# Synchronising the Vector engine's use of the broadcast rows and padding mask in a hand-synchronised AdaLN transformer block

A Trainium2 kernel in raw Bass, reviewed for correctness before it was run.

## The reference

~~~python
import numpy as np
import jax
import jax.numpy as jnp
def _softmax(x, axis=-1):
    return jax.nn.softmax(x, axis=axis)
def _gelu(x):
    return jax.nn.gelu(x, approximate=True)
def _silu(x):
    return jax.nn.silu(x)
def _sigmoid(x):
    return jax.nn.sigmoid(x)
def _layernorm(x, axis=-1, eps=1e-05):
    m = jnp.mean(x, axis=axis, keepdims=True)
    v = jnp.var(x, axis=axis, keepdims=True)
    return (x - m) / jnp.sqrt(v + eps)
def _scatter_add(tgt, idx, src, axis=0):
    return tgt.at[idx].add(src)
def _segment_sum(src, seg, n):
    return jax.ops.segment_sum(src, seg, n)
kernel_name = 'mk_cond_seq_d1_seqx_r4_7d0102'
def setup_inputs(seed: int=0):
    np.random.seed(seed)
    _w = jnp.asarray
    def _rec_inputs():
        import jax
        import jax.numpy as jnp
        _rk = jax.random.key(seed)
        x = -0.0002928 + 1 * jax.random.normal(jax.random.fold_in(_rk, 1), (16, 256, 256), jnp.float32)
        _lenS = 256 - jax.random.randint(jax.random.fold_in(_rk, 7), (16,), 0, max(1, 256 // 4) + 1, jnp.int32)
        _lenS2 = 256 - jax.random.randint(jax.random.fold_in(_rk, 8), (16,), 0, max(1, 256 // 4) + 1, jnp.int32)
        fside_SxS_0 = -1.39391e-07 + 0.0999914 * jax.random.normal(jax.random.fold_in(_rk, 12), (256, 256), jnp.float32)
        cond_1024 = 0.00786388 + 1.0143 * jax.random.normal(jax.random.fold_in(_rk, 13), (16, 256), jnp.float32)
        _validS = jnp.arange(256)[None, :] < _lenS[:, None]
        _validS2 = jnp.arange(256)[None, :] < _lenS2[:, None]
        _causal = jnp.tril(jnp.ones((256, 256), dtype=bool))
        mask_SxS_ff0 = jnp.where(jnp.ones((256, 256), dtype=bool), 0.0, -1000000000.0).astype(jnp.float32)
        mask_BxS_bf0 = jnp.logical_not(jnp.ones((16, 256), dtype=bool))
        return (x, fside_SxS_0, cond_1024, mask_SxS_ff0, mask_BxS_bf0)
    x, fside_SxS_0, cond_1024, mask_SxS_ff0, mask_BxS_bf0 = _rec_inputs()
    def _L0_cond_setup():
        import jax, jax.numpy as jnp
        import numpy as np
        NUM_HEADS = 16
        LN_EPS = 1e-05
        def _linear(x, W, b):
            return x @ W + b
        def _adaln(x, c, Wss, bss):
            mu = jnp.mean(x, axis=-1, keepdims=True)
            var = jnp.mean((x - mu) ** 2, axis=-1, keepdims=True)
            h = (x - mu) * jax.lax.rsqrt(var + LN_EPS)
            ss = _linear(jax.nn.silu(c), Wss, bss)
            s, sh = jnp.split(ss, 2, axis=-1)
            return (1.0 + s)[:, None, :] * h + sh[:, None, :]
        key = jax.random.key(seed)
        ks = jax.random.split(key, 16)
        B, L, H = (2, 512, 256)
        Dff = 4 * H
        sc = 0.02
        inp = {'x': jax.random.normal(ks[0], (B, L, H), jnp.float32), 'attn_mask': jnp.zeros((L, L), jnp.float32), 'attn_bias': jax.random.normal(ks[1], (L, L), jnp.float32) * 0.1, 't_vec': jax.random.normal(ks[2], (B, H), jnp.float32), 'key_padding_mask': jnp.zeros((B, L), jnp.bool_), 'Wqkv': jax.random.normal(ks[3], (H, 3 * H), jnp.float32) * sc, 'bqkv': jnp.zeros((3 * H,), jnp.float32), 'Wproj': jax.random.normal(ks[4], (H, H), jnp.float32) * sc, 'bproj': jnp.zeros((H,), jnp.float32), 'Wss1': jax.random.normal(ks[5], (H, 2 * H), jnp.float32) * sc, 'bss1': jnp.zeros((2 * H,), jnp.float32), 'Wss2': jax.random.normal(ks[6], (H, 2 * H), jnp.float32) * sc, 'bss2': jnp.zeros((2 * H,), jnp.float32), 'Wmlp1': jax.random.normal(ks[7], (H, Dff), jnp.float32) * sc, 'bmlp1': jnp.zeros((Dff,), jnp.float32), 'Wmlp2': jax.random.normal(ks[8], (Dff, H), jnp.float32) * sc, 'bmlp2': jnp.zeros((H,), jnp.float32)}
        return inp
    _L0_cond_all = _L0_cond_setup()
    _L0_cond_in = {k: v for k, v in _L0_cond_all.items() if k in ('Wqkv', 'bqkv', 'Wproj', 'bproj', 'Wss1', 'bss1', 'Wss2', 'bss2', 'Wmlp1', 'bmlp1', 'Wmlp2', 'bmlp2')}
    del _L0_cond_all
    return {'x': x, 'fside_SxS_0': fside_SxS_0, 'cond_1024': cond_1024, 'mask_SxS_ff0': mask_SxS_ff0, 'mask_BxS_bf0': mask_BxS_bf0, 'L0_cond_Wqkv': _L0_cond_in['Wqkv'], 'L0_cond_bqkv': _L0_cond_in['bqkv'], 'L0_cond_Wproj': _L0_cond_in['Wproj'], 'L0_cond_bproj': _L0_cond_in['bproj'], 'L0_cond_Wss1': _L0_cond_in['Wss1'], 'L0_cond_bss1': _L0_cond_in['bss1'], 'L0_cond_Wss2': _L0_cond_in['Wss2'], 'L0_cond_bss2': _L0_cond_in['bss2'], 'L0_cond_Wmlp1': _L0_cond_in['Wmlp1'], 'L0_cond_bmlp1': _L0_cond_in['bmlp1'], 'L0_cond_Wmlp2': _L0_cond_in['Wmlp2'], 'L0_cond_bmlp2': _L0_cond_in['bmlp2']}
def reference(x, fside_SxS_0, cond_1024, mask_SxS_ff0, mask_BxS_bf0, L0_cond_Wqkv, L0_cond_bqkv, L0_cond_Wproj, L0_cond_bproj, L0_cond_Wss1, L0_cond_bss1, L0_cond_Wss2, L0_cond_bss2, L0_cond_Wmlp1, L0_cond_bmlp1, L0_cond_Wmlp2, L0_cond_bmlp2):
    import jax
    import jax.numpy as jnp
    def _L0_cond_ref(x, attn_mask, attn_bias, t_vec, key_padding_mask, Wqkv, bqkv, Wproj, bproj, Wss1, bss1, Wss2, bss2, Wmlp1, bmlp1, Wmlp2, bmlp2):
        import jax, jax.numpy as jnp
        import numpy as np
        NUM_HEADS = 16
        LN_EPS = 1e-05
        def _linear(x, W, b):
            return x @ W + b
        def _adaln(x, c, Wss, bss):
            mu = jnp.mean(x, axis=-1, keepdims=True)
            var = jnp.mean((x - mu) ** 2, axis=-1, keepdims=True)
            h = (x - mu) * jax.lax.rsqrt(var + LN_EPS)
            ss = _linear(jax.nn.silu(c), Wss, bss)
            s, sh = jnp.split(ss, 2, axis=-1)
            return (1.0 + s)[:, None, :] * h + sh[:, None, :]
        B, L, H = x.shape
        nh = NUM_HEADS
        hd = H // nh
        h = _adaln(x, t_vec, Wss1, bss1)
        qkv = _linear(h, Wqkv, bqkv).reshape(B, L, 3, nh, hd)
        q = qkv[:, :, 0].transpose(0, 2, 1, 3)
        k = qkv[:, :, 1].transpose(0, 2, 1, 3)
        v = qkv[:, :, 2].transpose(0, 2, 1, 3)
        scores = jnp.einsum('bhqd,bhkd->bhqk', q, k) / jnp.sqrt(jnp.asarray(hd, x.dtype))
        scores = scores + attn_mask + attn_bias
        big_neg = jnp.finfo(scores.dtype).min
        scores = jnp.where(key_padding_mask[:, None, None, :], big_neg, scores)
        w = jax.nn.softmax(scores, axis=-1)
        attn_out = jnp.einsum('bhqk,bhkd->bhqd', w, v)
        attn_out = attn_out.transpose(0, 2, 1, 3).reshape(B, L, H)
        x = x + _linear(attn_out, Wproj, bproj)
        h2 = _adaln(x, t_vec, Wss2, bss2)
        m = _linear(jax.nn.gelu(_linear(h2, Wmlp1, bmlp1), approximate=False), Wmlp2, bmlp2)
        return x + m
    x = _L0_cond_ref(x, mask_SxS_ff0, fside_SxS_0, cond_1024, mask_BxS_bf0, L0_cond_Wqkv, L0_cond_bqkv, L0_cond_Wproj, L0_cond_bproj, L0_cond_Wss1, L0_cond_bss1, L0_cond_Wss2, L0_cond_bss2, L0_cond_Wmlp1, L0_cond_bmlp1, L0_cond_Wmlp2, L0_cond_bmlp2)
    return x
_drawn_inputs = setup_inputs
def setup_inputs(seed=0):
    import zlib
    import numpy as np
    out = dict(_drawn_inputs(seed))
    spreads = {'mask_SxS_ff0': (0.0, 2.0),
     'L0_cond_bqkv': (0.0, 0.1),
     'L0_cond_bproj': (0.0, 0.1),
     'L0_cond_bss1': (0.0, 0.798),
     'L0_cond_bss2': (0.0, 0.505),
     'L0_cond_bmlp1': (0.0, 0.1),
     'L0_cond_bmlp2': (0.0, 0.1)}
    factors = {'fside_SxS_0': 40.811, 'L0_cond_Wss1': 2.867}
    for name, (base, spread) in spreads.items():
        noise = np.random.default_rng([zlib.crc32(name.encode()), seed]).standard_normal(out[name].shape)
        drawn = base * np.exp(spread * noise) if base else spread * noise
        out[name] = jnp.asarray(drawn.astype(out[name].dtype))
    for name, factor in factors.items():
        out[name] = (out[name] * factor).astype(out[name].dtype)
    return out
~~~

## The kernel before

This version failed with a data race:

~~~text
RaceCondition: Single-core race (core 0)
READ(pad_keys) without proper synchronization with prior op WRITE(pad_keys) that updates ld_cols to 64, but this READ only waited on ld_cols >= 0. The prior op is SDMA packets on HWDGE queue of Activation (qActDynamicHW) engines 0,1,2,3,4,5,6,7,8,9,10,11,12,13,14,15 (#7 on engine 0).
Prior Instruction I-893 : ACT DMACopy out=[dt.uint8@pad_keys_set:[[4096, 128], [1, 4096]]] in=[dt.uint8@in_mask_BxS_bf0_dram_set:[[0, 128], [1, 4096]]] queue=qActDynamicHW mode=Copy oob_is_err=True cce_op=AluOpType.bypass single_packet=False ant_dge_precooked=True  update:S[ld_cols]+=16
Current Instruction I-1393 : DVE TensorScalarPtr wait:S[base_ready]>=1 out=[dt.float32@bias_set:[[512, 128], [1, 512]]] in=[dt.uint8@pad_keys_set:[[4096, 128], [0, 2], [1, 256]], -340282346638528860000000000000000000000, dt.float32@base_bias_set:[[512, 128], [1, 512]]] op0=AluOpType.mult reverse0=False op1=AluOpType.add reverse1=False apply_transpose=False is_tensor_scalar_addr=False is_scalar_tensor_tensor=True is_tensor_tensor_scan=False negate_second_output=False  update:S[bias_ready]++1
~~~

~~~python
from contextlib import ExitStack
import concourse.bass as bass
from concourse import mybir
F32 = mybir.dt.float32
F32R = mybir.dt.float32r
U8 = mybir.dt.uint8
ALU = mybir.AluOpType
ACT = mybir.ActivationFunctionType
P = 128
LN_EPS = 1e-5
FLT_MAX = 3.4028234663852886e38
def wait(eng, sem, value):
    if isinstance(value, int) and value <= 0:
        return
    eng.wait_ge(sem, value)
def build_block(nc, x, attn_bias, cond, attn_mask, key_padding, w_qkv, b_qkv, w_proj, b_proj,
                w_ss1, b_ss1, w_ss2, b_ss2, w_mlp1, b_mlp1, w_mlp2, b_mlp2, out):
    B, S, H = x.shape
    NH = 16
    D = H // NH
    DFF = w_mlp1.shape[1]
    TT = S // P
    CT = H // P
    FT = DFF // P
    PAIRS = NH // 2
    GROUPS = NH // 4
    UNITS = PAIRS * 2
    ROWS = 96
    STACK_DMAS = 20
    SCALE = float(D) ** -0.5
    assert (S, H, D, TT, CT, FT) == (256, 256, 16, 2, 2, 8)
    with ExitStack() as ctx:
        def sb(name, shape, dt=F32):
            return ctx.enter_context(nc.sbuf_tensor(name, shape, dt))
        def bank(name):
            return ctx.enter_context(nc.psum_tensor(name, [P, 2, S], F32))
        def sem(name):
            return ctx.enter_context(nc.semaphore(name))
        tokens = sb("tokens", [P, B, TT, H])
        wqkv_hi = sb("wqkv_hi", [P, CT, 3 * H], F32R)
        wqkv_lo = sb("wqkv_lo", [P, CT, 3 * H], F32R)
        wproj_hi = sb("wproj_hi", [P, CT, H], F32R)
        wproj_lo = sb("wproj_lo", [P, CT, H], F32R)
        w1_hi = sb("w1_hi", [P, CT, DFF], F32R)
        w1_lo = sb("w1_lo", [P, CT, DFF], F32R)
        w2_hi = sb("w2_hi", [P, FT, H], F32R)
        w2_lo = sb("w2_lo", [P, FT, H], F32R)
        ident = sb("ident", [P, P])
        mod = sb("mod", [P, 8, B])
        bias_cols = sb("bias_cols", [P, 20])
        b_qk_col, b_ss_col, b_1_col = bias_cols[:, 0:4], bias_cols[:, 4:12], bias_cols[:, 12:20]
        b_v_row = sb("b_v_row", [P, H])
        b_proj_row = sb("b_proj_row", [P, H])
        b_2_row = sb("b_2_row", [P, H])
        pad_keys = sb("pad_keys", [P, B, S], U8)
        base_bias = sb("base_bias", [P, TT, S])
        bias = sb("bias", [P, TT, S])
        ln_st = sb("ln_st", [P, TT, 6])
        ln_mv = sb("ln_mv", [P, TT, 2])
        ln_ve = sb("ln_ve", [P, TT])
        ln_rs = sb("ln_rs", [P, TT])
        minus_half = sb("minus_half", [P, TT])
        xhat = sb("xhat", [P, TT, H])
        hT = sb("hT", [P, CT, S])
        hT_hi = sb("hT_hi", [P, CT, S], F32R)
        hT_lo = sb("hT_lo", [P, CT, S], F32R)
        qk_hi = sb("qk_hi", [P, 4, S], F32R)
        qk_lo = sb("qk_lo", [P, 4, S], F32R)
        stack = sb("stack", [ROWS, 2, NH, S], F32R)
        v_next = sb("v_next", [P, TT, H])
        v_ones = sb("v_ones", [P, TT, NH, 32])
        shifted = sb("shifted", [P, 8, 2, S])
        row_max = sb("row_max", [P, UNITS, 2])
        probs_t = sb("probs_t", [P, 8, 2, S])
        attn_t = sb("attn_t", [P, GROUPS, S])
        inv_sum = sb("inv_sum", [P, TT, NH])
        attn = sb("attn", [P, TT, NH, D])
        attnT_hi = sb("attnT_hi", [P, CT, S], F32R)
        attnT_lo = sb("attnT_lo", [P, CT, S], F32R)
        gelu = shifted[:, 0:4].rearrange("p a b c -> p (a b) c")
        gelu_hi = sb("gelu_hi", [P, FT, S], F32R)
        gelu_lo = sb("gelu_lo", [P, FT, S], F32R)
        result = sb("result", [P, TT, H])
        bias_rows = attn_t[0:20, 3, 0:P]
        cnd, cnd_e, cnd_r = (attn_t[0:B, n] for n in range(3))
        siluT = sb("siluT", [P, CT, B])
        w1_raw = probs_t[:, 0:4].rearrange("p a b c -> p (a b c)").rearrange("p (t n) -> p t n", t=CT)
        w2_raw = probs_t[:, 4:8].rearrange("p a b c -> p (a b c)").rearrange("p (t n) -> p t n", t=FT)
        wss_raw = shifted[:, 0:4].rearrange("p a b c -> p (a b c)").rearrange("p (l t n) -> p l t n", l=2, t=CT)
        wqkv_raw = shifted[:, 4:7].rearrange("p a b c -> p (a b c)").rearrange("p (t n) -> p t n", t=CT)
        wproj_raw = shifted[:, 7].rearrange("p b c -> p (b c)").rearrange("p (t n) -> p t n", t=CT)
        scores_ps = [bank("scores_ps0"), bank("scores_ps1")]
        trans_ps = [bank("trans_ps0"), bank("trans_ps1")]
        attn_ps = [bank("attn_ps0"), bank("attn_ps1")]
        job_x = bank("job_x")
        job_y = bank("job_y")
        ld_cond, ld_wss, ld_qkv, ld_proj, ld_w1, ld_w2 = (sem(n) for n in (
            "ld_cond", "ld_wss", "ld_qkv", "ld_proj", "ld_w1", "ld_w2"))
        ld_rows, ld_cols, ld_bias, x_loaded = (sem(n) for n in (
            "ld_rows", "ld_cols", "ld_bias", "x_loaded"))
        cols_transposed, cols_ready = sem("cols_transposed"), sem("cols_ready")
        stack_zeroed, half_ready = sem("stack_zeroed"), sem("half_ready")
        ident_zero, ident_ready, consts_ready = sem("ident_zero"), sem("ident_ready"), sem("consts_ready")
        cond_exp, cond_chain, silu_ready = sem("cond_exp"), sem("cond_chain"), sem("silu_ready")
        silu_transposed, siluT_ready, mod_products, mod_sum, mod_ready = (sem(n) for n in (
            "silu_transposed", "siluT_ready", "mod_products", "mod_sum", "mod_ready"))
        wq_scaled, wqkv_rounded, wqkv_split = sem("wq_scaled"), sem("wqkv_rounded"), sem("wqkv_split")
        w_rounded, w_split = sem("w_rounded"), sem("w_split")
        base_ready, bias_ready, bq_scaled = sem("base_ready"), sem("bias_ready"), sem("bq_scaled")
        ln_stats, ln_moments, ln_var_eps, ln_rstd, xhat_ready = (sem(n) for n in (
            "ln_stats", "ln_moments", "ln_var_eps", "ln_rstd", "xhat_ready"))
        x_transposed, h_modulated, h_rounded, h_split = (sem(n) for n in (
            "x_transposed", "h_modulated", "h_rounded", "h_split"))
        q_products, k_products, v_products = sem("q_products"), sem("k_products"), sem("v_products")
        q_rounded, k_rounded, q_split, k_split = (sem(n) for n in (
            "q_rounded", "k_rounded", "q_split", "k_split"))
        v_evacuated, v_installed = sem("v_evacuated"), sem("v_installed")
        stack_loaded = [sem(f"stack_loaded{g}") for g in range(GROUPS)]
        scores_ready, maxed, shift_done, transposed, exp_done, attended = (sem(n) for n in (
            "scores_ready", "maxed", "shift_done", "transposed", "exp_done", "attended"))
        attn_evacuated, o_transposed, sums_inverted, normalized = (sem(n) for n in (
            "attn_evacuated", "o_transposed", "sums_inverted", "normalized"))
        n_transposed, n_rounded, n_split = sem("n_transposed"), sem("n_rounded"), sem("n_split")
        proj_products, x_biased, x1_ready, x1_biased = (sem(n) for n in (
            "proj_products", "x_biased", "x1_ready", "x1_biased"))
        up_products, gelu_ready, gelu_rounded, gelu_split = (sem(n) for n in (
            "up_products", "gelu_ready", "gelu_rounded", "gelu_split"))
        down_products, result_ready, stored = sem("down_products"), sem("result_ready"), sem("stored")
        block = ctx.enter_context(nc.Block())
        @block.sync
        def _(sp):
            sp.dma_start(cnd, cond).then_inc(ld_cond, 16)
            x_view = x.rearrange("b (t p) c -> p b t c", p=P)
            out_view = out.rearrange("b (t p) c -> p b t c", p=P)
            def load_x(b):
                wait(sp, x_loaded, 16 * b)
                sp.nop(nofuse=True)
                sp.dma_start(tokens[:, bass.ds(b, 1)], x_view[:, bass.ds(b, 1)]).then_inc(x_loaded, 16)
            load_x(0)
            sp.dma_start(wqkv_raw, w_qkv.rearrange("(t p) n -> p t n", p=P)).then_inc(ld_qkv, 16)
            load_x(1)
            for layer, w in ((0, w_ss1), (1, w_ss2)):
                sp.dma_start(wss_raw[:, layer], w.rearrange("(t p) n -> p t n", p=P)).then_inc(ld_wss, 16)
            for t in range(TT):
                sp.dma_start(base_bias[:, t], attn_bias[t * P:(t + 1) * P, :]).then_inc(ld_bias, 16)
                sp.dma_start(bias[:, t], attn_mask[t * P:(t + 1) * P, :]).then_inc(ld_bias, 16)
            load_x(2)
            sp.dma_start(wproj_raw, w_proj.rearrange("(t p) n -> p t n", p=P)).then_inc(ld_proj, 16)
            sp.dma_start(w1_raw, w_mlp1.rearrange("(t p) n -> p t n", p=P)).then_inc(ld_w1, 16)
            sp.dma_start(w2_raw, w_mlp2.rearrange("(t p) n -> p t n", p=P)).then_inc(ld_w2, 16)
            def load_stack(b, g):
                for h in range(4 * g, 4 * g + 4):
                    rows = slice(D * (h % 8), D * (h % 8) + D)
                    tile = h // 8
                    for dst, src in (
                            (stack[0:D, :, h], qk_hi[rows, tile::2]),
                            (stack[D:2 * D, 0, h], qk_hi[rows, tile]),
                            (stack[D:2 * D, 1, h], qk_lo[rows, 2 + tile]),
                            (stack[2 * D:3 * D, 0, h], qk_lo[rows, tile]),
                            (stack[2 * D:3 * D, 1, h], qk_hi[rows, 2 + tile])):
                        sp.dma_start(dst.bitcast(F32), src.bitcast(F32)).then_inc(stack_loaded[g], 16)
            def next_stack(b):
                sp.wait_ge(q_split, 2 * b + 2)
                sp.wait_ge(k_split, 2 * b + 2)
                for g in range(GROUPS):
                    wait(sp, scores_ready, UNITS * (b - 1) + 4 * g + 4 if not (isinstance(b, int) and b == 0) else 0)
                    load_stack(b, g)
            sp.wait_ge(stack_zeroed, 1)
            next_stack(0)
            next_stack(1)
            load_x(3)
            with sp.Fori(1, B - 3) as b:
                next_stack(b + 1)
                load_x(b + 3)
            next_stack(B - 2)
            next_stack(B - 1)
            with sp.Fori(0, B) as c:
                sp.wait_ge(result_ready, c + 1)
                sp.nop(nofuse=True)
                sp.dma_start(out_view[:, bass.ds(c, 1)], result[:].rearrange("p (o t) c -> p o t c", o=1)).then_inc(stored, 16)
                sp.wait_ge(stored, 16 * c + 16)
                sp.nop(nofuse=True)
        @block.gpsimd
        def _(pool):
            pool.memset(ident[:], 0.0).then_inc(ident_zero, 1)
            pool.wait_ge(ident_zero, 1)
            pool.affine_select(out=ident[:], in_=ident[:], compare_op=ALU.not_equal, fill=1.0, base=0,
                               pattern=[[-1, P]], channel_multiplier=1).then_inc(ident_ready, 1)
            pool.memset(minus_half[:], -0.5).then_inc(half_ready, 1)
            pool.memset(stack[:].bitcast(F32), 0.0).then_inc(stack_zeroed, 1)
            pool.wait_ge(half_ready, 1)
            def rstd(i):
                pool.wait_ge(ln_var_eps, i + 1)
                wait(pool, xhat_ready, 2 * i)
                pool.tensor_tensor(ln_rs[:], ln_ve[:], minus_half[:], ALU.pow).then_inc(ln_rstd, 1)
            rstd(0)
            rstd(1)
            for n, (raw, hi, lo) in enumerate(((wproj_raw, wproj_hi, wproj_lo), (w1_raw, w1_hi, w1_lo),
                                               (w2_raw, w2_hi, w2_lo))):
                pool.wait_ge(w_rounded, n + 1)
                pool.tensor_tensor(lo[:], raw, hi[:].bitcast(F32), ALU.subtract).then_inc(w_split, 1)
            def add_b_proj(b):
                pool.wait_ge(xhat_ready, 2 * b + 2)
                xb = tokens[:, bass.ds(b, 1)].rearrange("p o t c -> p (o t) c")
                pool.tensor_tensor(xb, xb, b_proj_row[:].unsqueeze(1).to_broadcast([P, TT, H]),
                                   ALU.add).then_inc(x_biased, 1)
            def shift_unit(b, u):
                pool.wait_ge(maxed, 2 * (UNITS * b + u) + 2)
                s = shifted[:, u % 8]
                pool.tensor_tensor(s, s, row_max[:, u, :].unsqueeze(2).to_broadcast([P, 2, S]),
                                   ALU.subtract).then_inc(shift_done, 1)
            pool.wait_ge(ld_cols, 16 * 4)
            add_b_proj(0)
            add_b_proj(1)
            def batch(b, has_next2=True):
                for u in range(UNITS):
                    shift_unit(b, u)
                    if u == 3 and has_next2:
                        rstd(b + 2)
                    if u == 9 and has_next2:
                        add_b_proj(b + 2)
            batch(0)
            with pool.Fori(1, B - 2) as b:
                batch(b)
            batch(B - 2, False)
            batch(B - 1, False)
            rstd(B)
            rstd(B + 1)
            def add_b_2(c):
                pool.wait_ge(xhat_ready, 2 * (B + c) + 2)
                xb = tokens[:, bass.ds(c, 1)].rearrange("p o t c -> p (o t) c")
                pool.tensor_tensor(xb, xb, b_2_row[:].unsqueeze(1).to_broadcast([P, TT, H]),
                                   ALU.add).then_inc(x1_biased, 1)
            with pool.Fori(0, B - 2) as c:
                add_b_2(c)
                rstd(B + c + 2)
            add_b_2(B - 2)
            add_b_2(B - 1)
        @block.scalar
        def _(act):
            for r0, n, src in ((0, 4, b_qkv[0:2 * H]), (4, 4, b_ss1), (8, 4, b_ss2), (12, FT, b_mlp1)):
                act.dma_start(bias_rows[r0:r0 + n], src.rearrange("(t p) -> t p", p=P)).then_inc(ld_rows, 16)
            for row, src in ((b_v_row, b_qkv[2 * H:3 * H]), (b_proj_row, b_proj), (b_2_row, b_mlp2)):
                act.dma_start(row[:], src.rearrange("(o n) -> o n", o=1).to_broadcast([P, H])).then_inc(ld_cols, 16)
            act.dma_start(pad_keys[:], key_padding.rearrange("(o b) n -> o b n", o=1).to_broadcast([P, B, S])).then_inc(ld_cols, 16)
            act.wait_ge(ld_cond, 16)
            act.activation(cnd_e, cnd, ACT.Exp, scale=-1.0).then_inc(cond_exp, 1)
            for raw, hi, ld in ((wproj_raw, wproj_hi, ld_proj), (w1_raw, w1_hi, ld_w1), (w2_raw, w2_hi, ld_w2)):
                act.wait_ge(ld, 16)
                act.activation(hi[:], raw, ACT.Copy).then_inc(w_rounded, 1)
            def modulate(i, b, layer, free):
                act.wait_ge(x_transposed, i + 1)
                wait(act, h_split, i)
                for t in range(CT):
                    act.activation(hT[:, t], job_y[:, t], ACT.Identity,
                                   scale=mod[:, 4 * layer + t, bass.ds(b, 1)],
                                   bias=mod[:, 4 * layer + CT + t, bass.ds(b, 1)]).then_inc(h_modulated, 1)
            def round_q(b):
                act.wait_ge(q_products, b + 1)
                for g in range(GROUPS):
                    wait(act, stack_loaded[g], 16 * STACK_DMAS * b)
                for t in range(2):
                    act.activation(qk_hi[:, t], job_x[:, t], ACT.Identity,
                                   bias=b_qk_col[:, t:t + 1]).then_inc(q_rounded, 1)
            def round_k(b):
                act.wait_ge(k_products, b + 1)
                for t in range(2):
                    act.activation(qk_hi[:, 2 + t], job_y[:, t], ACT.Identity,
                                   bias=b_qk_col[:, 2 + t:3 + t]).then_inc(k_rounded, 1)
            def exp_unit(b, p, kt):
                n = UNITS * b + 2 * p + kt
                act.wait_ge(transposed, n + 1)
                if kt == 0:
                    wait(act, attended, GROUPS * b + p // 2 - 1)
                act.activation(probs_t[:, 2 * (p % 4) + kt], trans_ps[kt][:], ACT.Exp).then_inc(exp_done, 1)
            def evacuate_attn(b, j):
                act.wait_ge(attended, GROUPS * b + 2 * j + 2)
                wait(act, o_transposed, 2 * b)
                act.activation(attn_t[:, 2 * j:2 * j + 2], attn_ps[j][:], ACT.Copy).then_inc(attn_evacuated, 1)
            def round_attn(b):
                act.wait_ge(n_transposed, b + 1)
                wait(act, proj_products, b)
                act.activation(attnT_hi[:], job_x[:], ACT.Copy).then_inc(n_rounded, 1)
            act.wait_ge(mod_ready, 1)
            act.wait_ge(ld_cols, 16 * 4)
            act.wait_ge(bq_scaled, 1)
            modulate(0, 0, 0, None)
            round_q(0)
            round_k(0)
            act.wait_ge(v_products, 1)
            modulate(1, 1, 0, None)
            act.wait_ge(w_split, 3)
            def batch(b, prev=True, cur=True, nxt=True, nxt2=True):
                for s in range(PAIRS):
                    for kt in range(2):
                        if s >= 3 and cur:
                            exp_unit(b, s - 3, kt)
                        if s < 3 and prev:
                            exp_unit(b - 1, s + 5, kt)
                    if s == 0 and nxt:
                        round_q(b + 1)
                    if s == 1 and nxt:
                        round_k(b + 1)
                    if s == 3 and prev:
                        evacuate_attn(b - 1, 1)
                    if s == 3 and nxt2:
                        act.wait_ge(v_products, b + 2)
                        modulate(b + 2, b + 2, 0, None)
                    if s == 5 and prev:
                        round_attn(b - 1)
                    if s == 7 and cur:
                        evacuate_attn(b, 0)
            batch(0, prev=False)
            with act.Fori(1, B - 2) as b:
                batch(b)
            batch(B - 2, nxt2=False)
            batch(B - 1, nxt=False, nxt2=False)
            batch(B, cur=False, nxt=False, nxt2=False)
            def modulate2(c):
                wait(act, up_products, 4 * c)
                modulate(B + c, c, 1, None)
            def gelu_chunk(c):
                for j in range(4):
                    act.wait_ge(up_products, 4 * c + j + 1)
                    wait(act, gelu_split, 4 * (c - 1) + j + 1)
                    ps = (scores_ps + trans_ps)[j]
                    for k in range(2):
                        act.activation(gelu[:, 2 * j + k], ps[:, k], ACT.Gelu,
                                       bias=b_1_col[:, 2 * j + k:2 * j + k + 1]).then_inc(gelu_ready, 1)
            modulate2(0)
            gelu_chunk(0)
            with act.Fori(1, B) as c:
                modulate2(c)
                gelu_chunk(c)
        @block.vector
        def _(dve):
            dve.memset(v_ones[:], 1.0).then_inc(consts_ready, 1)
            dve.wait_ge(cond_exp, 1)
            dve.tensor_scalar(cnd_e, cnd_e, 1.0, None, ALU.add).then_inc(cond_chain, 1)
            dve.wait_ge(cond_chain, 1)
            dve.reciprocal(cnd_r, cnd_e).then_inc(cond_chain, 1)
            dve.wait_ge(cond_chain, 2)
            dve.tensor_tensor(cnd_e, cnd, cnd_r, ALU.mult).then_inc(silu_ready, 1)
            def tokens_of(b):
                return tokens[:, bass.ds(b, 1)].rearrange("p o t c -> p (o t) c")
            def ln_moments_of(i, b):
                for t in range(TT):
                    dve.bn_stats(ln_st[:, t], tokens_of(b)[:, t]).then_inc(ln_stats, 1)
                dve.wait_ge(ln_stats, 2 * i + 2)
                dve.nop(nofuse=True)
                for t in range(TT):
                    dve.bn_aggr(ln_mv[:, t], ln_st[:, t]).then_inc(ln_moments, 1)
                dve.wait_ge(ln_moments, 2 * i + 2)
                dve.tensor_scalar(ln_ve[:], ln_mv[:, :, 1], LN_EPS, None, ALU.add).then_inc(ln_var_eps, 1)
            def ln_normalize(i, b):
                dve.wait_ge(ln_rstd, i + 1)
                wait(dve, x_transposed, i)
                for t in range(TT):
                    dve.tensor_scalar(xhat[:, t], tokens_of(b)[:, t], ln_mv[:, t, 0:1], ln_rs[:, t:t + 1],
                                      ALU.subtract, ALU.mult).then_inc(xhat_ready, 1)
            dve.wait_ge(x_loaded, 16)
            ln_moments_of(0, 0)
            ln_normalize(0, 0)
            dve.wait_ge(ld_qkv, 16)
            dve.tensor_scalar(wqkv_raw[:, :, 0:H], wqkv_raw[:, :, 0:H], SCALE, None, ALU.mult).then_inc(wq_scaled, 1)
            dve.wait_ge(wq_scaled, 1)
            dve.tensor_copy(wqkv_hi[:], wqkv_raw).then_inc(wqkv_rounded, 1)
            dve.wait_ge(wqkv_rounded, 1)
            dve.tensor_tensor(wqkv_lo[:], wqkv_raw, wqkv_hi[:].bitcast(F32), ALU.subtract).then_inc(wqkv_split, 1)
            dve.wait_ge(cols_transposed, 1)
            dve.tensor_copy(bias_cols[:], job_y[:, 0, 0:20]).then_inc(cols_ready, 1)
            dve.wait_ge(cols_ready, 1)
            dve.tensor_scalar(bias_cols[:, 0:2], bias_cols[:, 0:2], SCALE, None, ALU.mult).then_inc(bq_scaled, 1)
            dve.wait_ge(silu_transposed, 1)
            dve.tensor_copy(siluT[:], job_x[:, :, 0:B]).then_inc(siluT_ready, 1)
            dve.wait_ge(mod_products, 1)
            dve.tensor_tensor(mod[:], job_x[:, 0, 0:8 * B].rearrange("p (m b) -> p m b", b=B),
                              b_ss_col.unsqueeze(2).to_broadcast([P, 8, B]), ALU.add).then_inc(mod_sum, 1)
            dve.wait_ge(mod_sum, 1)
            scales = mod[:].rearrange("p (l k t) b -> p l k (t b)", l=2, k=2)[:, :, 0]
            dve.tensor_scalar(scales, scales, 1.0, None, ALU.add).then_inc(mod_ready, 1)
            dve.wait_ge(x_loaded, 32)
            ln_moments_of(1, 1)
            ln_normalize(1, 1)
            dve.wait_ge(ld_bias, 16 * 4)
            dve.tensor_tensor(base_bias[:], bias[:], base_bias[:], ALU.add).then_inc(base_ready, 1)
            dve.wait_ge(base_ready, 1)
            def make_bias(b):
                wait(dve, maxed, 2 * UNITS * b)
                pad = pad_keys[:, bass.ds(b, 1)].to_broadcast([P, TT, S])
                dve.scalar_tensor_tensor(bias[:], pad, -FLT_MAX, base_bias[:], ALU.mult, ALU.add).then_inc(bias_ready, 1)
            def split_h(i):
                dve.wait_ge(h_modulated, 2 * i + 2)
                dve.tensor_copy(hT_hi[:], hT[:]).then_inc(h_rounded, 1)
                dve.wait_ge(h_rounded, i + 1)
                dve.tensor_tensor(hT_lo[:], hT[:], hT_hi[:].bitcast(F32), ALU.subtract).then_inc(h_split, 1)
            def split_qk(b, side, ps, rounded, split):
                dve.wait_ge(rounded, 2 * b + 2)
                for t in range(2):
                    n = 2 * side + t
                    dve.scalar_tensor_tensor(qk_lo[:, n], ps[:, t], b_qk_col[:, n:n + 1],
                                             qk_hi[:, n].bitcast(F32), ALU.add, ALU.subtract).then_inc(split, 1)
            def evacuate_v(b):
                dve.wait_ge(v_products, b + 1)
                wait(dve, v_installed, b)
                dve.tensor_tensor(v_next[:], job_x[:], b_v_row[:].unsqueeze(1).to_broadcast([P, TT, H]),
                                  ALU.add).then_inc(v_evacuated, 1)
            def install_v(b):
                dve.wait_ge(v_evacuated, b + 1)
                wait(dve, attended, GROUPS * b)
                dve.tensor_copy(v_ones[:, :, :, 0:D], v_next[:].rearrange("p t (h d) -> p t h d", d=D)).then_inc(v_installed, 1)
            def bias_and_max(b, u):
                n = UNITS * b + u
                p, qt = u // 2, u % 2
                dve.wait_ge(scores_ready, n + 1)
                if qt == 0:
                    wait(dve, transposed, n - 6)
                dve.nop(nofuse=True)
                for k in range(2):
                    dve.tensor_tensor_reduce(out=shifted[:, u % 8, k], in0=scores_ps[qt][:, k], in1=bias[:, qt],
                                             scale=1.0, scalar=-FLT_MAX, op0=ALU.add, op1=ALU.max,
                                             accum_out=row_max[:, u, k:k + 1]).then_inc(maxed, 1)
            def normalize(b, qt):
                ps = (job_x, job_y)[qt][:].rearrange("p a b -> p (a b)").rearrange("p (h e) -> p h e", e=32)
                dve.wait_ge(o_transposed, 2 * b + qt + 1)
                dve.reciprocal(inv_sum[:, qt], ps[:, :, D]).then_inc(sums_inverted, 1)
                dve.wait_ge(sums_inverted, 2 * b + qt + 1)
                wait(dve, n_transposed, b)
                dve.tensor_tensor(attn[:, qt], ps[:, :, 0:D], inv_sum[:, qt].unsqueeze(2).to_broadcast([P, NH, D]),
                                  ALU.mult).then_inc(normalized, 1)
            def split_attn(b):
                dve.wait_ge(n_rounded, b + 1)
                dve.tensor_tensor(attnT_lo[:], job_x[:], attnT_hi[:].bitcast(F32), ALU.subtract).then_inc(n_split, 1)
            def first_residual(b):
                dve.wait_ge(proj_products, b + 1)
                dve.wait_ge(x_biased, b + 1)
                xb = tokens[:, bass.ds(b, 1)].rearrange("p o t c -> p (o t) c")
                dve.tensor_tensor(xb, job_y[:], xb, ALU.add).then_inc(x1_ready, 1)
            make_bias(0)
            split_h(0)
            split_qk(0, 0, job_x, q_rounded, q_split)
            split_qk(0, 1, job_y, k_rounded, k_split)
            evacuate_v(0)
            dve.wait_ge(v_products, 1)
            split_h(1)
            dve.wait_ge(w_split, 3)
            dve.wait_ge(mod_products, 1)
            dve.wait_ge(bias_ready, 1)
            def batch(b, prev=True, cur=True, nxt=True, nxt2=True):
                for s in range(PAIRS):
                    if cur:
                        bias_and_max(b, 2 * s)
                        bias_and_max(b, 2 * s + 1)
                    if s == 0 and nxt2:
                        dve.wait_ge(x_loaded, 16 * (b + 3))
                        ln_moments_of(b + 2, b + 2)
                    if s == 1 and nxt:
                        split_qk(b + 1, 0, job_x, q_rounded, q_split)
                    if s == 2 and nxt:
                        split_qk(b + 1, 1, job_y, k_rounded, k_split)
                    if s == 2 and nxt2:
                        ln_normalize(b + 2, b + 2)
                    if s == 3 and cur:
                        install_v(b)
                    if s == 3 and nxt:
                        evacuate_v(b + 1)
                    if s == 4 and prev:
                        normalize(b - 1, 0)
                        normalize(b - 1, 1)
                    if s == 5 and nxt2:
                        split_h(b + 2)
                    if s == 6 and prev:
                        split_attn(b - 1)
                    if s == 7 and nxt:
                        make_bias(b + 1)
                    if s == 7 and prev:
                        first_residual(b - 1)
                    if s == 7 and nxt:
                        dve.wait_ge(bias_ready, b + 2)
            batch(0, prev=False)
            with dve.Fori(1, B - 2) as b:
                batch(b)
            batch(B - 2, nxt2=False)
            batch(B - 1, nxt=False, nxt2=False)
            batch(B, cur=False, nxt=False, nxt2=False)
            def split_gelu(c, j):
                dve.wait_ge(gelu_ready, 8 * c + 2 * j + 2)
                if j == 0:
                    wait(dve, down_products, c)
                part = slice(2 * j, 2 * j + 2)
                dve.tensor_copy(gelu_hi[:, part], gelu[:, part]).then_inc(gelu_rounded, 1)
                dve.wait_ge(gelu_rounded, 4 * c + j + 1)
                dve.tensor_tensor(gelu_lo[:, part], gelu[:, part], gelu_hi[:, part].bitcast(F32),
                                  ALU.subtract).then_inc(gelu_split, 1)
            def second_residual(c):
                dve.wait_ge(down_products, c + 1)
                dve.wait_ge(x1_biased, c + 1)
                wait(dve, stored, 16 * c)
                xb = tokens[:, bass.ds(c, 1)].rearrange("p o t c -> p (o t) c")
                dve.tensor_tensor(result[:], attn_ps[0][:], xb, ALU.add).then_inc(result_ready, 1)
            def mlp_chunk(c, prev=True, nxt=True, nxt2=True):
                if nxt:
                    split_h(B + c + 1)
                if nxt2:
                    ln_moments_of(B + c + 2, c + 2)
                for j in range(4):
                    split_gelu(c, j)
                    if j == 0 and prev:
                        second_residual(c - 1)
                if nxt2:
                    ln_normalize(B + c + 2, c + 2)
            dve.wait_ge(x1_ready, B)
            ln_moments_of(B, 0)
            ln_normalize(B, 0)
            ln_moments_of(B + 1, 1)
            ln_normalize(B + 1, 1)
            split_h(B)
            mlp_chunk(0, prev=False)
            with dve.Fori(1, B - 2) as c:
                mlp_chunk(c)
            mlp_chunk(B - 2, nxt2=False)
            mlp_chunk(B - 1, nxt=False, nxt2=False)
            second_residual(B - 1)
        @block.tensor
        def _(pe):
            def products(out, terms):
                last = None
                for n, (l_hi, l_lo, r_hi, r_lo) in enumerate(terms):
                    pe.matmul(out, l_hi, r_hi, start=(n == 0), stop=False)
                    pe.matmul(out, l_hi, r_lo, start=False, stop=False)
                    last = pe.matmul(out, l_lo, r_hi, start=False, stop=(n == len(terms) - 1))
                return last
            def transpose_x(i):
                pe.wait_ge(xhat_ready, 2 * i + 2)
                for t in range(TT):
                    for c in range(CT):
                        last = pe.transpose(job_y[:, c, t * P:(t + 1) * P], xhat[:, t, c * P:(c + 1) * P], ident[:])
                last.then_inc(x_transposed, 1)
            def qk_tiles(b, side, ps, done):
                for t in range(2):
                    cols = slice((2 * side + t) * P, (2 * side + t + 1) * P)
                    last = products(ps[:, t], [(wqkv_hi[:, c, cols], wqkv_lo[:, c, cols], hT_hi[:, c], hT_lo[:, c])
                                               for c in range(CT)])
                last.then_inc(done, 1)
            def q_tiles(b):
                pe.wait_ge(h_split, b + 1)
                wait(pe, v_evacuated, b)
                wait(pe, n_split, b - 2)
                qk_tiles(b, 0, job_x, q_products)
            def k_tiles(b):
                pe.wait_ge(h_modulated, 2 * b + 2)
                wait(pe, x1_ready, b - 2)
                qk_tiles(b, 1, job_y, k_products)
            def v_tiles(b):
                pe.wait_ge(q_split, 2 * b + 2)
                for t in range(TT):
                    rows = slice(t * P, (t + 1) * P)
                    last = products(job_x[:, t], [(hT_hi[:, c, rows], hT_lo[:, c, rows], wqkv_hi[:, c, 2 * H:3 * H],
                                                   wqkv_lo[:, c, 2 * H:3 * H]) for c in range(CT)])
                last.then_inc(v_products, 1)
            def scores(b, p, qt):
                n = UNITS * b + 2 * p + qt
                if qt == 0 and p % 2 == 0:
                    pe.wait_ge(stack_loaded[p // 2], 16 * STACK_DMAS * (b + 1))
                wait(pe, maxed, 2 * (n - 1))
                for k in range(2):
                    h = 2 * p + k
                    last = pe.matmul(scores_ps[qt][:, k], stack[:, 0, h, qt * P:(qt + 1) * P], stack[:, 1, h, :],
                                     start=True, stop=True)
                last.then_inc(scores_ready, 1)
            def transpose_scores(b, p, kt):
                n = UNITS * b + 2 * p + kt
                if kt == 0:
                    pe.wait_ge(shift_done, n + 2)
                wait(pe, exp_done, n - 1)
                for k in range(2):
                    for qt in range(TT):
                        last = pe.transpose(trans_ps[kt][:, k, qt * P:(qt + 1) * P],
                                            shifted[:, 2 * (p % 4) + qt, k, kt * P:(kt + 1) * P], ident[:])
                last.then_inc(transposed, 1)
            def attend(b, g):
                pe.wait_ge(exp_done, UNITS * b + 4 * g + 4)
                if g == 0:
                    pe.wait_ge(v_installed, b + 1)
                if g % 2 == 0:
                    wait(pe, attn_evacuated, 2 * b - 1 + g // 2)
                for kt in range(2):
                    for k in range(4):
                        h = 4 * g + k
                        last = pe.matmul(attn_ps[g // 2][32 * k:32 * k + 32, g % 2], v_ones[:, kt, h, :],
                                         probs_t[:, 2 * ((h // 2) % 4) + kt, h % 2], start=(kt == 0), stop=(kt == 1),
                                         tile_position=(0, 32 * k))
                last.then_inc(attended, 1)
            def transpose_o(b, qt):
                if qt == 0:
                    pe.wait_ge(attn_evacuated, 2 * b + 2)
                for g in range(GROUPS):
                    last = pe.transpose((job_x, job_y)[qt][:, g // 2, (g % 2) * P:(g % 2 + 1) * P],
                                        attn_t[:, g, qt * P:(qt + 1) * P], ident[:])
                last.then_inc(o_transposed, 1)
            def transpose_attn(b):
                pe.wait_ge(normalized, 2 * b + 2)
                for t in range(TT):
                    for c in range(CT):
                        src = attn[:, t].rearrange("p h d -> p (h d)")[:, c * P:(c + 1) * P]
                        last = pe.transpose(job_x[:, c, t * P:(t + 1) * P], src, ident[:])
                last.then_inc(n_transposed, 1)
            def project(b):
                pe.wait_ge(n_split, b + 1)
                for t in range(TT):
                    rows = slice(t * P, (t + 1) * P)
                    last = products(job_y[:, t], [(attnT_hi[:, c, rows], attnT_lo[:, c, rows], wproj_hi[:, c],
                                                   wproj_lo[:, c]) for c in range(CT)])
                last.then_inc(proj_products, 1)
            pe.wait_ge(ident_ready, 1)
            pe.wait_ge(ld_rows, 16 * 4)
            pe.transpose(job_y[:, 0, 0:20], bias_rows, ident[0:20, 0:20]).then_inc(cols_transposed, 1)
            pe.wait_ge(silu_ready, 1)
            for c in range(CT):
                last = pe.transpose(job_x[:, c, 0:B], cnd_e[:, c * P:(c + 1) * P], ident[0:B, 0:B])
            last.then_inc(silu_transposed, 1)
            pe.wait_ge(siluT_ready, 1)
            pe.wait_ge(ld_wss, 32)
            for m in range(8):
                for c in range(CT):
                    last = pe.matmul(job_x[:, 0, m * B:(m + 1) * B],
                                     wss_raw[:, m // 4, c, (m % 4) * P:(m % 4 + 1) * P], siluT[:, c],
                                     start=(c == 0), stop=(c == CT - 1))
            last.then_inc(mod_products, 1)
            pe.wait_ge(cols_ready, 1)
            transpose_x(0)
            pe.wait_ge(wqkv_split, 1)
            pe.wait_ge(mod_sum, 1)
            q_tiles(0)
            k_tiles(0)
            v_tiles(0)
            pe.wait_ge(k_split, 2)
            transpose_x(1)
            pe.wait_ge(consts_ready, 1)
            def batch(b, prev=True, cur=True, nxt=True, nxt2=True):
                for s in range(PAIRS):
                    for half in range(2):
                        if cur:
                            scores(b, s, half)
                        if s >= 3 and cur:
                            transpose_scores(b, s - 3, half)
                        if s < 3 and prev:
                            transpose_scores(b - 1, s + 5, half)
                    if s == 1 and prev:
                        attend(b - 1, 2)
                    if s == 3 and prev:
                        attend(b - 1, 3)
                    if s == 5 and cur:
                        attend(b, 0)
                    if s == 7 and cur:
                        attend(b, 1)
                    if s == 0 and nxt:
                        q_tiles(b + 1)
                    if s == 1 and nxt:
                        k_tiles(b + 1)
                    if s == 2 and nxt:
                        v_tiles(b + 1)
                    if s == 3 and nxt2:
                        pe.wait_ge(k_split, 2 * b + 4)
                        transpose_x(b + 2)
                    if s == 4 and prev:
                        if nxt:
                            pe.wait_ge(v_evacuated, b + 2)
                        if nxt2:
                            pe.wait_ge(h_modulated, 2 * b + 6)
                        transpose_o(b - 1, 0)
                        transpose_o(b - 1, 1)
                    if s == 5 and prev:
                        transpose_attn(b - 1)
                    if s == 7 and prev:
                        project(b - 1)
            batch(0, prev=False)
            with pe.Fori(1, B - 2) as b:
                batch(b)
            batch(B - 2, nxt2=False)
            batch(B - 1, nxt=False, nxt2=False)
            batch(B, cur=False, nxt=False, nxt2=False)
            up_ps = scores_ps + trans_ps
            def mlp_up(c):
                pe.wait_ge(h_split, B + c + 1)
                for j in range(4):
                    wait(pe, gelu_ready, 8 * (c - 1) + 2 * j + 2)
                    for k in range(2):
                        cols = slice((2 * j + k) * P, (2 * j + k + 1) * P)
                        last = products(up_ps[j][:, k], [(w1_hi[:, t, cols], w1_lo[:, t, cols], hT_hi[:, t], hT_lo[:, t])
                                                         for t in range(CT)])
                    last.then_inc(up_products, 1)
            def mlp_down(c):
                wait(pe, result_ready, c)
                for t in range(TT):
                    rows = slice(t * P, (t + 1) * P)
                    if t == 0:
                        pe.wait_ge(gelu_split, 4 * c + 4)
                    last = products(attn_ps[0][:, t], [(gelu_hi[:, f, rows], gelu_lo[:, f, rows], w2_hi[:, f], w2_lo[:, f])
                                                       for f in range(FT)])
                last.then_inc(down_products, 1)
            def transpose_x2(c):
                wait(pe, h_modulated, 2 * (B + c))
                transpose_x(B + c)
            pe.wait_ge(x1_ready, B)
            pe.wait_ge(w_split, 3)
            transpose_x2(0)
            mlp_up(0)
            transpose_x2(1)
            with pe.Fori(1, B - 1) as c:
                mlp_up(c)
                mlp_down(c - 1)
                transpose_x2(c + 1)
            mlp_up(B - 1)
            mlp_down(B - 2)
            mlp_down(B - 1)
_INS = ['x', 'fside_SxS_0', 'cond_1024', 'mask_SxS_ff0', 'mask_BxS_bf0', 'L0_cond_Wqkv', 'L0_cond_bqkv',
        'L0_cond_Wproj', 'L0_cond_bproj', 'L0_cond_Wss1', 'L0_cond_bss1', 'L0_cond_Wss2', 'L0_cond_bss2',
        'L0_cond_Wmlp1', 'L0_cond_bmlp1', 'L0_cond_Wmlp2', 'L0_cond_bmlp2']
def kernel(**inputs):
    import numpy as _np
    import concourse.bacc as _bacc
    from concourse import mybir as _mybir
    from concourse.bass_utils import run_bass_kernel_spmd as _run
    nc = _bacc.Bacc("TRN2", target_bir_lowering=False, num_devices=1)
    arrays, args = {}, []
    for name in _INS:
        a = _np.ascontiguousarray(inputs[name])
        if a.dtype == _np.bool_:
            a = a.view(_np.uint8)
        arrays[f"in_{name}_dram"] = a
        args.append(nc.dram_tensor(f"in_{name}_dram", a.shape, _mybir.dt.from_np(a.dtype), kind="ExternalInput").ap())
    shape = _np.asarray(inputs['x']).shape
    args.append(nc.dram_tensor("out_0_dram", shape, _mybir.dt.float32, kind="ExternalOutput").ap())
    build_block(nc, *args)
    r = _run(nc, [arrays], core_ids=[0])
    return r.results[0]["out_0_dram"]
~~~

## The change

The kernel computes a conditioned attention and MLP block over 16 batches, with raw semaphores on five engines and a software pipeline that carries each batch's attention tail into the next batch's steps. This change makes the Vector engine wait for all four row and mask loads counted by `ld_cols` before it builds the first attention bias. The wait covers `pad_keys` in `make_bias` and `b_v_row` in `evacuate_v` for the rest of the program.

~~~diff
--- before.py
+++ after.py
@@ -435,8 +435,9 @@
                 dve.wait_ge(proj_products, b + 1)
                 dve.wait_ge(x_biased, b + 1)
                 xb = tokens[:, bass.ds(b, 1)].rearrange("p o t c -> p (o t) c")
                 dve.tensor_tensor(xb, job_y[:], xb, ALU.add).then_inc(x1_ready, 1)
+            dve.wait_ge(ld_cols, 16 * 4)
             make_bias(0)
             split_h(0)
             split_qk(0, 0, job_x, q_rounded, q_split)
             split_qk(0, 1, job_y, k_rounded, k_split)
~~~

## The check

The check is the build for the chip, then a run in the instruction-level simulator with its race detector on. The run must end, and the outputs must be finite and agree with the reference within bounds. The ways it can end:

A. it passes
B. a data race: two accesses to the same memory (SBUF, PSUM or DRAM) that nothing orders, a PSUM bank conflict among them
C. a semaphore race: a wait that different increments can meet, or an increment or clear that is not ordered with a wait and can change what the wait sees
D. deadlock or hang: instructions wait on each other for ever, whether the build finds the cycle, the simulator stops, or the run times out
E. NaN or inf turns up in an output or on the way
F. wrong values: finite, but they differ from the reference by more than the check allows
G. a read of memory that was never written or still holds another tile's data, or an access out of bounds
H. the build refuses the kernel: no space, an operand or instruction that the hardware rules do not allow, or a check of the builder such as low-precision accumulation
I. the chip stops the program with an error

## The review, before the run

**The changed line.** Four DMAs on the Activation queue each add 16 to `ld_cols`: three broadcast rows and `pad_keys`. `dve.wait_ge(ld_cols, 16 * 4)` needs the full 64, so no partial completion can satisfy it. The DMAs are issued at the head of the scalar program and wait for nothing, so no cycle arises. The reported access is closed, and later `make_bias` calls follow in DVE order.

**Setup aliases, safe.**
- `wss_raw`, `wqkv_raw` and `wproj_raw` lie in `shifted`. DVE waits for `mod_products` and `w_split` 3 before batch 0, and PE waits for `wqkv_split`.
- `w1_raw` and `w2_raw` lie in `probs_t`. ACT waits for `w_split` 3 before the first exp.
- `v_ones` is filled and later overwritten by DVE, ordered through PE's `consts_ready` wait and `scores_ready`.

**Rings, safe.**
- `shifted` slot u%8: `transposed >= n-6` covers both transposes of the pair four earlier.
- `probs_t`: at p=4 the wait is 4b+1, which is `attend(b,0)`. At p=0 it is 4b-1, which is `attend(b-1,2)`.
- `scores_ps` and `trans_ps`: waits of 2(n-1) on `maxed` and n-1 on `exp_done` free unit n-2 of the same bank.
- `stack`: 20 DMAs per group, which add 320 to `stack_loaded[g]` per batch. Reloads wait for `scores_ready`, so increments of two batches never overlap.
- `x_loaded`: each load waits for the previous one.

**MLP phase, safe.** `up_ps`, `gelu`, `gelu_hi`, `attn_ps[0]` and `result` each have a wait in both directions. The order `mlp_up(c)`, `mlp_down(c-1)`, `transpose_x2(c+1)` traces without a cycle.

**`job_x`.** `transpose_attn(b-1)` is read by `round_attn` and `split_attn`. `project(b-1)` waits for `n_split` b, so later PE writes to this bank are ordered.

**`job_y`, the doubtful bank.** `project(b-1)` writes it at s==7 and DVE's `first_residual(b-1)` reads it, raising `x1_ready` to b. The next PE writer must follow that read.
- In batches with `nxt`, the next writer is `k_tiles`, guarded by `wait(pe, x1_ready, b - 2)`.
- Batch 15 has no `k_tiles`. Its next writer is `transpose_o(14, 1)` at s==4. By then PE has waited on `maxed` counts for batch 15 units, which DVE issues after `first_residual(13)`. That edge is indirect but real.
- Batch 16 is `batch(B, cur=False, nxt=False, nxt2=False)`. It has no `k_tiles`, no `scores`, and neither wait in the `s == 4` branch. `project(14)` ended batch 15 on PE, and DVE's last act in batch 15 is `first_residual(14)`, raising `x1_ready` to 15. `transpose_o(15, 1)` then overwrites `job_y`.

The PE waits in batch 16 up to that write are:
- `shift_done` up to 256. This comes from Pool after `maxed` 512, which DVE raises in `bias_and_max(15, 15)`, before `first_residual(14)` in its program.
- `exp_done` up to 256, from ACT, which waits only on `transposed` and `attended`.
- `attn_evacuated` 30 and 32, from ACT, which waits on `attended` and `o_transposed`.

None descends from `first_residual(14)`. PE's last explicit `x1_ready` wait was 13, in `k_tiles(15)`; its next is `pe.wait_ge(x1_ready, B)`, after the attention phase. DVE's next instruction after that residual waits on `o_transposed` 31, which is PE's own output, so no return edge exists.

In time the read probably finishes well before the write. The earlier report, however, judged semaphore waits rather than clock overlap: it compared the `ld_cols` value waited on with the value the DMA reached. The same test applied to a PSUM write after a read on another engine should refuse this. It is also the same bank and quadrants, the pairing that the Trainium skill's page "PSUM — Partial Sum Buffer" says must be guarded by semaphore.

**Numerics.** The hi/lo products, the max-subtracted softmax and the sum from the ones columns are consistent. Head layouts and `mod` rows match the reference.

**Least trusted place.** `transpose_o(B-1, 1)` in the drain batch, against `first_residual(B-2)`.

Chances: A 11%, B 80%, C 2%, D 2%, E 1%, F 2%, G 1%, H 1%, I 0%.

Forecast: B

## The result

The version failed with a data race.

~~~text
PsumBankConflict: PSUM bank conflict (core 0): PE WRITE(job_y) and the earlier DVE READ(job_y) both use PSUM bank 7, partitions 0-31, and nothing orders them: the earlier instruction is DVE instruction #1383 and engine PE is only synchronized with DVE instructions through #1382. Two engines may not access one 2048-byte PSUM bank within the same 32-partition quadrant at the same time, reads included and whether or not their bytes overlap (here partitions 0-127 on DVE and 0-127 on PE): the bank is one single-ported RAM per partition and the hardware does not arbitrate. On trn2 the NEFF runs to completion and NRT reports TRAINIUM_NC_ERROR_TYPE_PSUM_COLLISION (NRT_EXEC_COMPLETED_WITH_ERR, code 1004), a colliding read can return corrupted data and a colliding Activation or DVE write is mostly dropped; measured for every pairing of a PE write, an Activation read or write and a DVE read or write in one block, clean across quadrants and across banks. Order the two with a semaphore wait, or put them on different banks. (neuron-cc's scheduler fences such pairs, in a pass concourse does not run; Tile serializes the accesses to each PSUM bank.)
Prior Instruction I-1921 : DVE TensorTensor wait:S[x_biased]>=15 out=[dt.float32@tokens_set+7168:[[8192, 128], [1, 512]]] in=[dt.float32@job_y_set:[[512, 128], [1, 512]], dt.float32@tokens_set+7168:[[8192, 128], [1, 512]]] op=AluOpType.add  update:S[x1_ready]++1
Current Instruction I-3281 :  PE Matmult out=[dt.float32@job_y_set:[[512, 128], [1, 128]]] in=[dt.float32@ident_set:[[128, 128], [1, 128]], dt.float32@attn_t_set+128:[[1024, 128], [1, 128]]] start_tensor_calc=True stop_tensor_calc=True is_transpose=True tile_size=(128, 128) tile_position=(0, 0) 
~~~

## The repair

A later version passed the same check. Against the failing version:

~~~diff
--- before.py
+++ after.py
@@ -595,6 +595,8 @@
             def transpose_o(b, qt):
                 if qt == 0:
                     pe.wait_ge(attn_evacuated, 2 * b + 2)
+                    wait(pe, n_split, b)
+                    wait(pe, x1_ready, b)
                 for g in range(GROUPS):
                     last = pe.transpose((job_x, job_y)[qt][:, g // 2, (g % 2) * P:(g % 2 + 1) * P],
                                         attn_t[:, g, qt * P:(qt + 1) * P], ident[:])
~~~

## Why

**The two accesses.** The tool names both ends. The earlier one is a DVE TensorTensor that waits for `x_biased` >= 15, reads `job_y` and writes `tokens_set+7168`. Each batch takes TT*H = 512 elements of `tokens`, so 7168 / 512 = 14. This is `first_residual(14)`, which raises `x1_ready` to 15.

The later one is a PE transpose of `attn_t_set+128` into `job_y`. Offset 128 is g = 0 with qt = 1, so it is the first transpose of `transpose_o(b, 1)`. `transpose_o(14, 1)` precedes `project(14)`, whose output that residual reads. The only later call is `transpose_o(15, 1)`, in `batch(B, cur=False, nxt=False, nxt2=False)`.

**Why nothing orders them.** In batches that prepare a next one, PE reaches `k_tiles(b + 1)` first. Its `wait(pe, x1_ready, b - 2)` becomes b - 1 in batch b, which covers `first_residual(b - 2)` before `job_y` is written again. The last two batches drop `k_tiles`.

- Batch 15 stays safe indirectly. By s == 4, `scores` has waited for `maxed` counts above 480, and DVE raises those after `first_residual(13)`.
- Batch 16 also drops `scores`. The waits in its s == 4 branch on `v_evacuated` and `h_modulated` are switched off by `nxt` and `nxt2`.

Before the write in batch 16, the DVE progress PE learns of comes through `shift_done` 256. Pool raises it after `maxed` 512, which is the second reduction of `bias_and_max(15, 15)`. `first_residual(14)` follows that in DVE's program. This agrees with "PE is only synchronized with DVE instructions through #1382" when the read is #1383. The waits on `exp_done` and `attn_evacuated` come from ACT and carry nothing later from DVE.

**The change under review.** `dve.wait_ge(ld_cols, 16 * 4)` has no part in this fault. The run no longer stops at the `pad_keys` read in `make_bias`, but at a PE transpose that conflicts with a residual far later in DVE's program. The unguarded transpose was already in the earlier version, which stopped before it was reported.

**The repair.** `wait(pe, x1_ready, b)` removes the fault. In `transpose_o(15, 0)` it waits for 15, the value `first_residual(14)` raises on completion. The qt = 1 transposes follow in PE order, so the read ends before the write.

It is a real edge, so it cures the hazard. It adds no cycle: `first_residual(b - 1)` needs `project(b - 1)`, which PE issued one batch earlier, and `x_biased`, which Pool raises without needing this transpose. Where `k_tiles` runs, it repeats a value already waited for. In batch 15 it makes the indirect edge explicit.

`wait(pe, n_split, b)` is not needed for this message, which concerns `job_y`. For `job_x` it repeats a wait of the same value, since `project(b - 1)` has already waited for `n_split` b earlier on PE. The `x1_ready` line alone should be enough (not run).

**Not settled.** The exact instruction that #1382 denotes is not printed. Whether read and write overlap in time is not shown either.

## On a chip

It could do harm: the Trainium skill's page "PSUM — Partial Sum Buffer" says the hardware does not arbitrate two engines on one bank and quadrant, raises `PSUM_COLLISION` with status 1004, and may return wrong data to the reader; a write that came earlier still would simply replace the projection before it was read. Harm needs the accesses to meet or swap in time; the code lets DVE start its read once `project(14)` and DVE's own reductions of batch 15 have finished, and after the last of these PE still has transposes and at least `attend(15, 3)` to do, so an overlap looks unlikely, but no chip run is shown.

## The review in hindsight

The review was right and named the very pair in the tool's message: `transpose_o(B-1, 1)` in the drain batch against `first_residual(B-2)`.

The deciding step was to ask, for each form of the batch, which instruction is the next PE writer of `job_y`, and which wait carries the DVE read to it. It first found the usual guard, `wait(pe, x1_ready, b - 2)` in `k_tiles`. It then saw that batches 15 and 16 have no `k_tiles`.

It did not stop at the missing explicit wait. It closed batch 15 through the `maxed` waits in `scores`, and only then listed the waits left in batch 16. Its finding that PE's knowledge of DVE ended at `maxed` 512, just before `first_residual(14)`, agrees with the tool's #1382 against #1383.

Its remark that "In time the read probably finishes well before the write" was an estimate that no run confirms, and the forecast did not rest on it.

It also cleared the changed line properly, with four increments of 16 against a wait for 64, instead of taking a correct change as evidence that the whole program was ordered.

## What to carry to other kernels

In a software pipeline whose last batches switch stages off, recheck every buffer in those batches: a dropped stage takes its waits with it, and another stage may have relied on them. For each PSUM bank, name the next writer in each form of the batch and follow a semaphore from the last reader to it. Put the wait in the function that overwrites the bank, so that it does not vanish with another stage, and check that the count it waits for is raised in each form of the batch. When a fix removes the first reported race, trace the rest of the program, because a report may show only the first fault.
